# A change to a kernel

A Trainium2 kernel in raw Bass. Each change is traced through the code before it is run; then its result is given, and at the end why.

## The kernel

This version passes the check below. Parts that the changes do not touch are left out, as marked.

~~~python
import numpy as np
import concourse.bass as bass
from concourse import mybir
F32 = mybir.dt.float32
F32R = mybir.dt.float32r
I32 = mybir.dt.int32
ALU = mybir.AluOpType
ACT = mybir.ActivationFunctionType
AX_X = mybir.AxisListType.X
P = 128
BATCH, SEQ, DM = 4, 256, 512
TOK = BATCH * SEQ
TT = TOK // P
KM = DM // P
HALF = 512
D_IN, N_ST, K_CONV, RANK = 1024, 16, 4, 32
KI = D_IN // P
# ... lines 18 to 21 left out
HEADS, GROUPS, HD = 32, 8, 128
HPG = HEADS // GROUPS
QT = SEQ // P
# ... lines 25 to 29 left out
C_ID, C_COS, C_SIN = 0, P, P + SEQ
C_COSK, C_SINK, C_MASK, C_END = P + 2 * SEQ, P + 3 * SEQ, P + 4 * SEQ, 2 * P + 4 * SEQ
V_CW = 0
# ... lines 33 to 38 left out
KB = 1024
class Places:
    def __init__(self, nc, tag, start, end):
        self.nc, self.tag, self.at, self.end = nc, tag, start, end
    def __call__(self, name, shape, dt=F32):
# ... lines 44 to 48 left out
class Stretches:
    def __init__(self, nc, *stretches):
        self.places = [Places(nc, f"stretch{i}", a, b) for i, (a, b) in enumerate(stretches)]
    def __call__(self, name, shape, dt=F32):
        size = int(np.prod(shape[1:])) * 4
        for p in self.places:
            if p.at + size <= p.end:
                return p(name, shape, dt)
        raise ValueError(f"no room for {name}")
# ... lines 58 to 66 left out
def at_least(eng, sem, value):
    if isinstance(value, int) and value <= 0:
        return
    eng.wait_ge(sem, value)
def paired_steps(eng, n, step, head=3, tail=0):
# ... lines 72 to 86 left out
def cols(i, width):
    return bass.ds(i * width, width)
# ... lines 89 to 107 left out
def finish_phase(nc, tag, M, place, K, hidden=None, gate=None, w_raw=None, acc=None,
                 out_scale=None, last_out=None, norm_only=False, ahead=(), x_loads=(), halves=None, next_split=(), next_products=()):
    signals = Signals(nc)
    sem = lambda n: signals(f"{tag}_{n}")
# ... lines 112 to 132 left out
    small = place("small", [P, 2, 32])
    tmp = place("tmp", [P, DM])
    xn = [place(f"xn{i}", [P, DM]) for i in range(2)]
    ident = M.const[:, C_ID:C_ID + P]
    ps_y = [M.ps[:, 2 * i + 1, :] for i in range(2)]
# ... lines 138 to 391 left out
def widen_phase(nc, tag, M, place, F, kind, raw_dram, base_dram=None, hidden=None,
                x_conv=None, gate=None, scales=None, coeff=None, second=None, diff=None, raw=None, base=None, ahead=(), next_w=None, begun=None):
    signals = Signals(nc)
    sem = lambda n: signals(f"{tag}_{n}")
# ... lines 396 to 415 left out
        at, held = place.at, F * DM * 4
# ... lines 417 to 419 left out
        place.at = at + held
# ... lines 421 to 423 left out
        M.next_halves = [next_wh[:, k, :] for k in range(F)], [next_wl[:, k, :] for k in range(F)]
        M.next_range = at, at + held
# ... lines 426 to 430 left out
    ps = [[M.ps[:, 4 * s + 2 * a:4 * s + 2 * a + 2, :].rearrange("p a c -> p (a c)") for a in range(2)] for s in range(2)]
    with nc.Block() as block:
# ... lines 433 to 547 left out
        def _(dve):
# ... lines 549 to 551 left out
            def whole(f, s):
                at_least(dve, w_sign, f + 1)
                for a, lo, hi in ((0, 0, WC // 2), (1, WC // 2, WC), (2, WC, RC)):
                    src = full[s][:, lo:hi]
                    dst = second[0][:, bass.ds(f, 1), :].rearrange("p a c -> p (a c)") if a == 2 else src
                    ins = nc.vector.scalar_tensor_tensor(dst, src, coeff[:, a:a + 1], base[s][:, lo:hi], ALU.mult, ALU.add)
                ins.then_inc(w_full, 1)
            def step(f, s):
# ... lines 560 to 567 left out
                if kind == "ssm":
                    m = mid[s][:, :].rearrange("p (b t) -> p b t", b=BATCH)
                    src = ps[s][0].rearrange("p (b t) -> p b t", b=BATCH)
                    for j in range(1, K_CONV):
                        at_least(dve, tap, 4 * f + j)
                        nc.vector.scalar_tensor_tensor(m[:, :, j:SEQ], src[:, :, 0:SEQ - j],
                                                       M.vec[:, bass.ds(f * K_CONV + V_CW + K_CONV - 1 - j, 1)],
                                                       m[:, :, j:SEQ], ALU.mult, ALU.add).then_inc(tap, 1)
                else:
# ... lines 577 to 579 left out
                    nc.vector.scalar_tensor_tensor(hidden[:, bass.ds(f, 1), :].rearrange("p a c -> p (a c)"), ps[s][1],
                                                   sc, mid[s % len(mid)][:, :], ALU.mult, ALU.mult).then_inc(second_done, 1)
# ... lines 582 to 586 left out
            if kind != "ssm":
                dve.wait_ge(second_done, F)
# ... lines 589 to 606 stand in the diff
    bm_in, cm_in, raw_ready, squared, mean_ready, eps_added = (sem("bm_in"), sem("cm_in"), sem("raw_ready"), sem("squared"),
                                                               sem("mean_ready"), sem("eps_added"))
    rooted, inverse, normed, kept, stored = sem("rooted"), sem("inverse"), sem("normed"), sem("kept"), sem("bc_stored")
    a_exp, a_done, pad_zero, pre = sem("a_exp"), sem("a_done"), sem("pad_zero"), sem("pre")
# ... lines 611 to 617 stand in the diff
    log1p = M.scratch32
    ps_b = M.ps[:, 0:2, :].rearrange("p a (c q) -> p (a c) q", q=P)
    ps_x = M.ps[0:NX, 0:2, :].rearrange("p a c -> p (a c)")
    ps_m = M.ps[0:NX, 2:4, :].rearrange("p a c -> p (a c)")
    ps_dt = [M.ps[:, 4 + i, :] for i in range(4)]
    size_act_by = lambda i: sum(j <= i for j in SIZE_ACT)
    size_dve_by = lambda i: i + 1 - size_act_by(i)
    bias = lambda f: M.vec[:, V_BDT + f:V_BDT + f + 1]
# ... lines 626 to 700 stand in the diff
                nc.gpsimd.tensor_tensor(flat_x[:, cols(s, SEQ)], flat_x[:, cols(s, SEQ)], flat_gate[:, cols(s, SEQ)],
# ... lines 702 to 783 stand in the diff
                nc.scalar.activation(log_part(h, f), ps_dt[i % 4], ACT.Abs, bias=bias(f)).then_inc(size_act, 1)
            def decline(i):
                h, f = i // KI, i % KI
                if i in SIZE_ACT:
                    act.wait_ge(size_act, size_act_by(i))
                    nc.scalar.activation(log_part(h, f), log_part(h, f), ACT.Exp, scale=-1.0).then_inc(exped, 1)
# ... lines 790 to 796 left out
            for h in range(2):
                act.wait_ge(raw_ready, h + 1)
                nc.scalar.activation(sq[:, halves[h]], ps_x[:, halves[h]], ACT.Square).then_inc(squared, 1)
                nc.scalar.activation(raw[:, halves[h]], ps_x[:, halves[h]], ACT.Copy).then_inc(kept, 1)
# ... lines 801 to 805 left out
                decline(i - 1)
            decline(KI - 1)
# ... lines 808 to 814 stand in the diff
                decline(i)
            act.wait_ge(exped, PIECES)
            act.wait_ge(positive, PIECES)
            for i, f in enumerate(LOG_ORDER):
                at_least(act, dt_done, i - 1)
# ... lines 820 to 862 stand in the diff
                    dve.wait_ge(size_act, size_act_by(i))
                else:
                    dve.wait_ge(pre, i + 1)
                part = dt[:, 2 * h:2 * h + 2, f * SEQ:(f + 1) * SEQ]
                drawn = ps_dt[i % 4].rearrange("p (b t) -> p b t", t=SEQ)
                nc.vector.tensor_scalar(part, drawn, bias(f), 0.0, ALU.add, ALU.max).then_inc(positive, 1)
                if i not in SIZE_ACT:
                    dve.wait_ge(positive, i + 1)
                    nc.vector.scalar_tensor_tensor(log_part(h, f).rearrange("p (b t) -> p b t", t=SEQ), part, -2.0, drawn,
                                                   ALU.mult, ALU.add).then_inc(size_dve, 1)
            def mean_eps(h):
                dve.wait_ge(mean_ready, h + 1)
                nc.vector.tensor_scalar(sq[:, halves[h]], ps_m[:, halves[h]], RMS_EPS, None, ALU.add).then_inc(eps_added, 1)
# ... lines 876 to 883 left out
            nc.vector.tensor_scalar(M.vec[:, V_AL:V_D], M.vec[:, V_AL:V_D], -1.0, None, ALU.mult).then_inc(a_done, 1)
# ... lines 885 to 891 left out
            dve.wait_ge(positive, PIECES)
            for i, f in enumerate(LOG_ORDER):
                dve.wait_ge(logged, i + 1)
# ... lines 895 to 954 stand in the diff
            for h in range(2):
                for k in range(KI):
                    if h == 1 and k == 2:
                        mean(0)
                    mm = nc.tensor.matmul(ps_x[:, halves[h]], wx[:, k, :], x_conv[:, 2 * h:2 * h + 2, k * SEQ:(k + 1) * SEQ],
                                          start=(k == 0), stop=(k == KI - 1))
                mm.then_inc(raw_ready, 1)
            mean(1)
            pe.wait_ge(pad_zero, 1)
            for i in range(PIECES):
# ... lines 965 to 967 left out
                if i == KI + 1:
                    for t in range(TT):
                        mm = nc.tensor.transpose(ps_b[:, t, :], ssm[:, t * P:(t + 1) * P], ident)
                    mm.then_inc(b_flipped, 1)
# ... lines 972 to 975 left out
                nc.tensor.matmul(ps_dt[i % 4], wdt[:, f * P:(f + 1) * P], ssm[:, halves[h]], start=True, stop=True).then_inc(pre, 1)
            pe.wait_ge(b_kept, 1)
            flip(0, 0)
            pe.wait_ge(diag_first, QT)
# ... lines 980 to 987 stand in the diff
    sem = lambda n: signals(f"kv_{n}")
    R = ROPE_HALF
    NF, VC = 3 * KM, GROUPS * HD
    BUFS = 4
# ... lines 992 to 995 left out
    RING = 3
# ... lines 997 to 1002 left out
    rows, total, coeff_done = sem("diff_rows"), sem("diff_total"), sem("coeff_done")
# ... lines 1004 to 1007 left out
    table = lambda c: M.const[:, c:c + SEQ].rearrange("p (b t) -> p b t", b=1).broadcast_to((P, BATCH, SEQ))
    ps = [M.ps[:, 2 * s:2 * s + 2, :].rearrange("p a c -> p (a c)") for s in range(BUFS)]
# ... lines 1010 to 1015 left out
    with nc.Block() as block:
        @block.sync
        def _(sp):
            for it, (kind, i) in enumerate(items):
# ... lines 1020 to 1022 left out
                src, dst = (w_kv[:, i * KM * P:(i + 1) * KM * P], raw[it % RING][:, 0:KM * P]) if kind == "step" else (w_v[:, i, :], raw[it % RING][:, :])
# ... lines 1024 to 1159 left out
def attention_mlp_phase(nc, M, place, raw, wqh, wql, K, V, acc, wq, wo, w_mlp, b_mlp, hidden, down, mid,
                        mw_raw, mw_base, mwh, mwl, xn, down_halves):
    signals = Signals(nc)
    sem = lambda n: signals(f"att_{n}")
    U = GROUPS * BATCH
    SCALE = float(HD) ** -0.5
# ... lines 1166 to 1169 left out
    flipped, p_hi, p_lo, v_hi, v_lo, summed, o_hi, o_lo, o_prod, added = (
        sem("flipped"), sem("p_hi"), sem("p_lo"), sem("v_hi"), sem("v_lo"), sem("summed"), sem("o_hi"), sem("o_lo"),
        sem("o_prod"), sem("added"))
# ... lines 1173 to 1194 left out
    mx, nm, sums, inv = (place(n, [P, 8]) for n in ("mx", "nm", "sums", "inv"))
    small = place("ln", [P, TT, 22])
    ident = M.const[:, C_ID:C_ID + P]
    ps_q = M.ps[:, 0:2, :].rearrange("p a c -> p (a c)")
    s0 = M.ps[:, 2, :].rearrange("p (h k) -> p h k", h=HPG)
    s1 = M.ps[:, 3:5, :].rearrange("p a (h k) -> p (a h) k", k=SEQ)
    X = [M.ps[:, 5 + i, :] for i in range(3)]
    turned_p = [M.ps[:, 2 + i, :] for i in range(3)]
    ps_t = [M.ps[:, i % 2, :] for i in range(TT)]
    HALVES = ((0, 0, 2, 3), (1, 0, 4, 7), (0, 1, 5, 6), (1, 1, 2, 3))
# ... lines 1205 to 1231 left out
            def load(g):
                if not isinstance(g, int):
                    sp.wait_ge(wo_lo, g)
                    sp.dma_start(raw[:, :], wq[:, cols(g, KM * QC)]).then_inc(raw_in, 16)
                at_least(sp, wq_lo, g)
                sp.dma_start(raw[:, :], wo[:, cols(g, HPG * DM)]).then_inc(raw_in, 16)
# ... lines 1238 to 1352 left out
            def body(g, b):
                if more(g, b):
                    queries(*after(g, b))
                behind = (g, b - 1) if b > 0 else (g - 1, BATCH - 1)
                any_behind = b > 0 or not (isinstance(g, int) and g == 0)
                early = HPG if ending(g, b, BATCH - 1) else HPG // 2
                if any_behind:
                    output(*behind, 0)
                    output(*behind, 1, 0, early)
                flips(g, b)
                if any_behind and early < HPG:
                    output(*behind, 1, early)
                attend(g, b)
                if more(g, b):
                    scores(*after(g, b))
# ... lines 1368 to 1473 left out
            def body(g, b):
                v = g * BATCH + b
                if more(g, b):
                    turn(*after(g, b))
                if b == 2 and not (isinstance(g, int) and g == GROUPS - 1):
                    query_weights(g + 1)
                if ending(g, b, 1):
                    difference_sign(0)
                if ending(g, b, 2):
                    y_norm(0)
                    y_norm(1)
                    mlp_high(0)
                at_least(act, summed, v * 2)
                for i in range(3):
                    act.wait_ge(flipped, v * 3 + i + 1)
                    nc.scalar.activation(ph[:, i, :], turned_p[i], ACT.Copy).then_inc(p_hi, 1)
                if ending(g, b, BATCH - 1):
                    x_norm(0)
                    x_norm(1)
                at_least(act, o_prod, v * QT)
                for t, x in ((0, X[2]), (1, X[0])):
                    act.wait_ge(summed, v * 2 + t + 1)
                    nc.scalar.activation(oh[t], x, ACT.Copy).then_inc(o_hi, 1)
                    if ending(g, b, BATCH - 1) and t == 0:
                        y_norm(2)
                if more(g, b):
                    values_high(*after(g, b))
                if b == 0:
                    output_weights(g)
                if more(g, b):
                    exps(*after(g, b))
                if ending(g, b, 2):
                    difference_sign(1)
# ... lines 1507 to 1572 left out
            def body(g, b):
                if ending(g, b, 2):
                    y_scale(0)
                if more(g, b):
                    sine(*after(g, b))
                if b == 2 and not (isinstance(g, int) and g == GROUPS - 1):
                    pool.wait_ge(q_done, g * BATCH + b + 2)
                    query_weights(g + 1)
                if b == 0:
                    output_weights(g)
                if ending(g, b, 0):
                    difference(0)
                if ending(g, b, 2):
                    pool.wait_ge(q_done, U)
                    residual(0)
                    residual(1)
                    mlp_low(0)
                    difference(1)
# ... lines 1591 to 1697 left out
            def keep(f):
                dve.wait_ge(prod, 2 * f - 2)
                dve.wait_ge(gated, f - 1)
                nc.vector.scalar_tensor_tensor(hidden[:, f, :], ps_m[f % 2][1], 1.0, mid[:, :], ALU.mult, ALU.mult).then_inc(kept, 1)
# ... lines 1702 to 1705 left out
            def body(g, b):
                v = g * BATCH + b
                last = ending(g, b, BATCH - 1)
                behind = not (isinstance(v, int) and v == 0) and not last
                if more(g, b):
                    cosine(*after(g, b))
                if behind:
                    accumulate(v - 1, (b - 1) % BATCH, 0)
                for i in range(3):
                    dve.wait_ge(p_hi, v * 3 + i + 1)
                    nc.vector.tensor_tensor(pl[:, i, :], turned_p[i], f32(ph[:, i, :]), ALU.subtract).then_inc(p_lo, 1)
                if last:
                    x_shift(0)
                    y_moments_of(1)
                    whole(1)
                    y_shift(1)
                if more(g, b):
                    rotate(*after(g, b))
                if behind:
                    accumulate(v - 1, (b - 1) % BATCH, 1)
                for t, x in ((0, X[2]), (1, X[0])):
                    dve.wait_ge(o_hi, v * 2 + t + 1)
                    nc.vector.tensor_tensor(ol[t], x, f32(oh[t]), ALU.subtract).then_inc(o_lo, 1)
                if more(g, b):
                    values_low(*after(g, b))
                    maxima(*after(g, b))
                if ending(g, b, 1):
                    y_moments_of(0)
                    whole(0)
                    y_shift(0)
                if ending(g, b, 2):
                    whole_down(0)
                    for t in range(QT):
                        accumulate(v, b, t)
                if more(g, b):
                    probabilities(*after(g, b))
                if ending(g, b, 2):
                    x_moments_of(0)
# ... lines 1744 to 1790 left out
def program(nc, D, out, stop_after=None, taps=None):
    M = type("Memory", (), {})()
    M.ps = nc.alloc_psum_tensor("psum", [P, 8, HALF], F32)
    base = (nc.sbuf_base + 31) // 32 * 32
    end = nc.sbuf_usable_end // 32 * 32
    resident = Places(nc, "res", base, base + 6 * KB)
    M.const = resident("const", [P, C_END])
    M.ones = resident("ones", [P, P])
    M.half = resident("half", [P, 1])
    M.diff_sums = resident("diff_sums", [P, 3, N_SUMS])
    M.row_sums = resident("row_sums", [P, 3])
    M.coeff = resident("coeff", [P, 3])
    z = resident.at
    at = lambda tag, kb: Places(nc, tag, z + kb * KB, end)
    M.x = at("tok", 0)("x", [P, TT, DM])
    opnd = at("opnd", 16)
    M.xh, M.xl = opnd("xh", [P, KM, TOK], F32R), opnd("xl", [P, KM, TOK], F32R)
    M.scratch32 = at("scratch", 16)("s", [P, 8 * TOK])
    mamba = at("ssm", 48)
    x_conv = mamba("x_conv", [P, BATCH, KI * SEQ])
    gate = mamba("gate", [P, BATCH, KI * SEQ])
    dt = mamba("dt", [P, BATCH, KI * SEQ])
    M.vec = mamba("vec", [P, V_END])
    free = (mamba.at - z + KB - 1) // KB
    par = at("par", free)
# ... lines 1816 to 1825 stand in the diff
    sc = [gu("gate_s", [P, F0]), gu("up_s", [P, F0])]
    kv = Places(nc, "kvr", end - 12 * KB, end)
# ... lines 1828 to 1836 left out
    finish_phase(nc, "n0", M, at("n0", free), 0, norm_only=True,
                 x_loads=[(t, M.x[:, t:u, :], tokens[:, t:u, :]) for t, u in ((1, 2), (2, 4), (4, TT))],
                 ahead=step_weights(in_raw, D["w_in"], 2 * KM * P) + [(M.vec[:, :], D["vec"]), (M.const[:, P:], D["const"][:, P:])])
    if stop_after == "n0": return M
    widen_phase(nc, "in", M, ssm_in, KI, "ssm", D["w_in"], x_conv=x_conv, gate=gate, raw=in_raw,
# ... lines 1842 to 1848 stand in the diff
    hidden = mlp("hidden", [P, F0, TOK])
    down_at = mlp.at
    down = mlp("down", [P, F0, DM], I32)
    down_low = Places(nc, "down_low", down_at, mlp.at)("wl", [P, F0, DM], F32R)
    scale_row = mlp("down_s", [P, DM])
    mlp0 = mlp.at
# ... lines 1855 to 1861 stand in the diff
                 next_products=[(4 * i + 2 * a, i, part(mi_wh[i], a), part(mi_wl[i], a)) for i in range(2) for a in range(2)],
                 ahead=step_weights(gu_raw, D["w_gu"], 2 * KM * P) + [(sc[0][:, :], D["gate_s"]), (sc[1][:, :], D["up_s"]),
                                                                        (down[:, :, :], D["w_down"]),
# ... lines 1865 to 1882 left out
    K, V = att("k", [P, GROUPS, TOK]), att("v", [P, TT, GROUPS * HD])
    M.K, M.V, M.ch = K, V, ch
# ... lines 1885 to 1888 left out
    place = Stretches(nc, (z + 64 * KB, z + 80 * KB), (z + 144 * KB, z + 176 * KB), (query.at, end))
# ... lines 1890 to 1902 left out
    last = Stretches(nc, (z + 16 * KB, z + 48 * KB), (z + 82 * KB, z + 100 * KB), (z + 176 * KB, z + 196 * KB))
# ... lines 1904 to 1966 left out
    D = {n: nc.dram_tensor(f"in_{n}", v.shape, mybir.dt.from_np(v.dtype), kind="ExternalInput").ap() for n, v in arrays.items()}
    D["bc"] = nc.dram_tensor("bc_rows", (BATCH, 2 * N_ST, SEQ), F32).ap()
# ... lines 1969 to 1972 left out
~~~

## The check

Each version is built for the chip and then run in the instruction-level simulator with its race detector on. The run must end, and the outputs must be finite and agree with the reference within bounds. A version can fail by a data race, a semaphore race, a deadlock, NaN or inf, wrong values, a read of memory that it has not written, or a refusal by the build. The simulator fills memory that was never written with NaN and refuses most reads of bytes that still belong to an earlier tile.

## Change 1, to the kernel above

~~~diff
--- before.py
+++ after.py
@@ -589,18 +589,22 @@
             if diff is not None:
                 dve.wait_ge(next_lo, F)
     signals.close()
-def scan_phase(nc, M, place, par, x_conv, gate, dt, bc_dram, bm, cm, b_turned, diag, w_next, w_next_dram, wx, wdt, block_mean):
+def scan_phase(nc, M, place, par, x_conv, gate, dt, bc_dram, bm, cm, b_turned, diag, more_decay, w_next, w_next_dram, wx, wdt, block_mean):
     signals = Signals(nc)
     sem = lambda n: signals(f"scan_{n}")
-    NH, QUADS, NC = N_ST // 2, 4, 2
+    NC, PAIRS, SLOTS, OWN = 2, 7, 3, 2
+    NT = NC * PAIRS
+    OWN_AT = (1, 4)
+    BANK, DECAY = (0, 1, 2, 3, 0, 4, 2, 3, 1, 4, 0, 3, 2, 4), (0, 1, 2, 0, 1, 2, 0, 1, 2, 3, 0, 1, 2, 3)
     CW = NC * SEQ
     HW = 2 * CW
     TILES = BATCH * KI
     w_in = sem("next_weight_in")
-    b_in, c_in = [sem("b_in0"), sem("b_in1")], [sem("c_in0"), sem("c_in1")]
-    c_own_in = [sem("c_own_in0"), sem("c_own_in1")]
+    b_in, c_in = sem("b_in"), [sem(f"c_in{h}") for h in range(SLOTS)]
+    c_own_in = [sem(f"c_own_in{i}") for i in range(OWN)]
     heads_zero, u_ready, u_flipped, u_turned = sem("heads_zero"), sem("u_ready"), sem("u_flipped"), sem("u_turned")
     inflow_pool, inflow_pe, decayed, scanned = sem("inflow_pool"), sem("inflow_pe"), sem("decayed"), sem("scanned")
+    decayed_first, y_copied, y_back = sem("decayed_first"), sem("y_copied"), sem("y_back")
     weighted, weighted_pool = sem("weighted"), sem("weighted_pool")
     summed, summed_pool, finished, skip_ready = sem("summed"), sem("summed_pool"), sem("finished"), sem("skip_ready")
     gated = sem("gated")
@@ -611,7 +615,7 @@
     size_act, size_dve, positive, exped = sem("magnitude_act"), sem("magnitude_dve"), sem("positive"), sem("exped")
     logged, dt_done, b_flipped, b_kept, diag_first = (sem("logged"), sem("dt_done"), sem("b_flipped"), sem("b_kept"),
                                                       sem("diag_first"))
-    B_OWN = RANK + NH
+    B_OWN = RANK + NC
     PIECES, LOG_ORDER = 2 * KI, (6, 0, 1, 7, 2, 3, 4, 5)
     SIZE_ACT = tuple(range(KI)) + (KI + 2, KI + 5)
     raw, sq, ssm = par("raw", [NX, TOK]), par("sq", [NX, TOK]), par("ssm", [P, TOK])
@@ -626,75 +630,81 @@
     ps_log = [M.ps[:, 1 + 4 * i:3 + 4 * i, :].rearrange("p a c -> p (a c)") for i in range(2)]
     log_part = lambda h, f: log1p[:, f * TOK + h * HALF:f * TOK + (h + 1) * HALF]
     halves = [slice(h * HALF, (h + 1) * HALF) for h in range(2)]
-    diag_made = [sem("diag_made0"), sem("diag_made1")]
-    shared = [[M.scratch32[:, (2 * r + h) * HW:(2 * r + h + 1) * HW] for h in range(2)] for r in range(2)]
-    own = [M.scratch32[:, 4 * HW + i * CW:4 * HW + (i + 1) * CW] for i in range(QUADS)]
-    small = [M.scratch32[:, 6 * HW + i * SEQ:6 * HW + (i + 1) * SEQ] for i in range(6)]
-    u, xd, ut = small[0:2], small[2:4], small[4:6]
-    decay_shared = [M.ps[:, 1 + i, :] for i in range(2)]
-    decay_own = [M.scratch32[:, 7 * HW + CW:8 * HW], place("decay", [P, CW])[:, :]]
-    state = [M.ps[:, 3 + i, :] for i in range(QUADS)]
+    diag_made = sem("diag_made")
+    slot = [[M.scratch32[:, r * HW:(r + 1) * HW] for r in range(2)]] + [[M.scratch32[:, h * HW:(h + 1) * HW]] * 2 for h in (2, 3)]
+    own = [M.scratch32[:, 4 * HW + i * CW:4 * HW + (i + 1) * CW] for i in range(OWN)]
+    small = [M.scratch32[:, 6 * HW + i * SEQ:6 * HW + (i + 1) * SEQ] for i in range(7)]
+    u, ut, xd, y_kept = small[0:2], small[2:4], small[4:6], small[6]
+    decay_first = M.ps[:, 1, :]
+    decay = [M.scratch32[:, 5 * HW + i * CW:5 * HW + (i + 1) * CW] for i in range(2)] + [d[:, :] for d in more_decay]
+    state = [M.ps[:, b, :] for b in (3, 4, 2, 5, 6)]
     by_state = lambda ap: ap.rearrange("p (n t) -> p n t", t=SEQ)
     ident = M.const[:, C_ID:C_ID + P]
-    ps_y = [M.ps[:, 7 * i, 0:SEQ] for i in range(2)]
-    ps_u = [M.ps[:, 7 * i, SEQ:HALF] for i in range(2)]
+    ps_y = M.ps[:, 7, 0:SEQ]
+    ps_u, ps_back = M.ps[:, 0, 0:SEQ], M.ps[:, 0, SEQ:HALF]
     flat_x = x_conv[:, :, :].rearrange("p b c -> p (b c)")
     flat_dt = dt[:, :, :].rearrange("p b c -> p (b c)")
     flat_gate = gate[:, :, :].rearrange("p b c -> p (b c)")
-    quarter = lambda r, i: shared[r][i // 2][:, (i % 2) * CW:(i % 2 + 1) * CW]
+    half_slot = lambda r, x: slot[x // 2][r][:, (x % 2) * CW:(x % 2 + 1) * CW]
+    state_of = lambda r, p: state[BANK[r * PAIRS + p]]
+    decay_of = lambda r, p: decay[DECAY[r * PAIRS + p]]
+    slot_of = {0: 1, 2: 2, 3: 3, 5: 4, 6: 5}
+    PLACE = tuple(range(PAIRS))
+    STATES_OF = tuple(NC * slot_of[p] if p in slot_of else 4 * SLOTS + NC * OWN_AT.index(p) for p in range(PAIRS))
+    def last_use(table, s, r, p):
+        i = r * PAIRS + p
+        j = max(k for k in range(-len(table), i) if table[k] == table[i])
+        return s - r + j // PAIRS, j % PAIRS
+    def scans_by(s, p):
+        return s * (PAIRS + 1) + p + 2
     weights = lambda n, k: cm[:, n:n + k, :].rearrange("p n t -> p (n t)")
     def pairs(eng, body):
-        body(0, 0, False)
-        with eng.Fori(1, KI // 2 - 1) as j:
-            body(0, j, False)
-        body(0, KI // 2 - 1, True)
-        with eng.Fori(1, BATCH - 1) as b:
-            with eng.Fori(0, KI // 2 - 1) as j:
+        for b in range(BATCH):
+            if b == 0:
+                body(0, 0, False)
+            with eng.Fori(int(b == 0), KI // 2 - 1) as j:
                 body(b, j, False)
             body(b, KI // 2 - 1, True)
-        with eng.Fori(0, KI // 2 - 1) as j:
-            body(BATCH - 1, j, False)
-        body(BATCH - 1, KI // 2 - 1, True)
     def final(b, r, switch):
-        return switch and r == 1 and isinstance(b, int) and b == BATCH - 1
+        return switch and r == 1 and b == BATCH - 1
     with nc.Block() as block:
         @block.sync
         def _(sp):
-            def rows(b, dst, n):
-                return dst, bc_dram[bass.ds(b, 1), n:n + 4, :].broadcast_to((P, 4, SEQ))
+            def rows(b, dst, n, k):
+                return dst, bc_dram[b:b + 1, n:n + k, :].broadcast_to((P, k, SEQ))
             def load(b):
-                for h in range(2):
-                    sp.wait_ge(inflow_pool, b * 2 * KI - 1 + h)
-                    sp.dma_start(*rows(b, bm[:, 4 * h:4 * h + 4, :], 4 * h)).then_inc(b_in[h], 16)
-                for h in range(2):
-                    sp.wait_ge(weighted, b * KI * QUADS - 2 + 2 * h)
-                    sp.dma_start(*rows(b, cm[:, NH + 4 * h:NH + 4 * h + 4, :], N_ST + NH + 4 * h)).then_inc(c_own_in[h], 16)
-                    sp.wait_ge(weighted_pool, b * KI * 2 - 1 + h)
-                    sp.dma_start(*rows(b, cm[:, 4 * h:4 * h + 4, :], N_ST + 4 * h)).then_inc(c_in[h], 16)
+                sp.wait_ge(inflow_pool, b * KI)
+                sp.dma_start(*rows(b, bm[:, :, :], 0, NC)).then_inc(b_in, 16)
+                for h in range(SLOTS):
+                    sp.wait_ge(weighted_pool, b * KI * SLOTS - 2 + h)
+                    sp.dma_start(*rows(b, cm[:, 4 * h:4 * h + 4, :], N_ST + 4 * h, 4)).then_inc(c_in[h], 16)
+                    if h < OWN:
+                        sp.wait_ge(weighted, b * KI * OWN - 1 + h)
+                        n = 4 * SLOTS + NC * h
+                        sp.dma_start(*rows(b, cm[:, n:n + NC, :], N_ST + n, NC)).then_inc(c_own_in[h], 16)
             sp.wait_ge(normed, 2)
             for b in range(BATCH):
                 sp.dma_start(bc_dram[b, :, :], ssm[RANK:NX, b * SEQ:(b + 1) * SEQ]).then_inc(stored, 16)
             sp.wait_ge(stored, 16 * BATCH)
-            sp.dma_start(bm[:, :, :], bc_dram[0:1, 0:NH, :].broadcast_to((P, NH, SEQ))).then_inc(bm_in, 16)
+            sp.dma_start(bm[:, :, :], bc_dram[0:1, 0:NC, :].broadcast_to((P, NC, SEQ))).then_inc(bm_in, 16)
             sp.dma_start(cm[:, :, :], bc_dram[0:1, N_ST:2 * N_ST, :].broadcast_to((P, N_ST, SEQ))).then_inc(cm_in, 16)
-            sp.wait_ge(pre, PIECES)
-            sp.wait_ge(b_flipped, 1)
+            for b in range(1, BATCH):
+                load(b)
+            sp.wait_ge(scanned, (BATCH - 1) * KI * (PAIRS + 1))
+            sp.wait_ge(u_ready, (BATCH - 1) * KI + 1)
             sp.dma_start(w_next[:, :, :], w_next_dram).then_inc(w_in, 16)
-            with sp.Fori(1, BATCH) as b:
-                load(b)
             sp.wait_ge(w_in, 16)
         @block.gpsimd
         def _(pool):
             def drive(s, r):
-                at_least(pool, inflow_pool, s * 2 - 2)
                 at_least(pool, u_flipped, s - 1)
                 nc.gpsimd.tensor_tensor(u[r], flat_dt[:, cols(s, SEQ)], flat_x[:, cols(s, SEQ)], ALU.mult).then_inc(u_ready, 1)
-            def inflow(s, r, h, b):
-                at_least(pool, b_in[h], b * 16)
-                at_least(pool, summed_pool, s * 2 - 3 + h)
+            def inflow(s, r, b):
+                at_least(pool, b_in, b * 16)
+                at_least(pool, summed_pool, (s - 2) * SLOTS + 1)
                 pool.wait_ge(u_ready, s + 1)
-                nc.gpsimd.tensor_tensor(by_state(shared[r][h]), bm[:, 4 * h:4 * h + 4, :],
-                                        u[r].rearrange("p (a t) -> p a t", a=1).broadcast_to((P, 4, SEQ)),
+                nc.gpsimd.tensor_tensor(by_state(half_slot(r, 0)), bm[:, :, :],
+                                        u[r].rearrange("p (a t) -> p a t", a=1).broadcast_to((P, NC, SEQ)),
                                         ALU.mult).then_inc(inflow_pool, 1)
             def gating(s):
                 pool.wait_ge(finished, s + 1)
@@ -702,82 +712,96 @@
                                         ALU.mult).then_inc(gated, 1)
             def weigh(s, r, h, b):
                 at_least(pool, c_in[h], b * 16)
-                pool.wait_ge(scanned, s * 2 * QUADS + 4 * h + 3)
-                nc.gpsimd.tensor_tensor(shared[r][h], shared[r][h], weights(4 * h, 4), ALU.mult).then_inc(weighted_pool, 1)
+                pool.wait_ge(scanned, scans_by(s, (0, 3, 6)[h]))
+                nc.gpsimd.tensor_tensor(slot[h][r], slot[h][r], weights(4 * h, 4), ALU.mult).then_inc(weighted_pool, 1)
             def body(b, j, switch):
                 for r in range(2):
                     s = b * KI + j * 2 + r
                     nb = b + 1 if switch and r == 1 else b
+                    first = isinstance(s, int) and s == 0
                     last = final(b, r, switch)
+                    if not first:
+                        weigh(s - 1, 1 - r, 2, b - 1 if isinstance(s, int) and s % KI == 0 else b)
                     if not last:
                         drive(s + 1, 1 - r)
                     weigh(s, r, 0, b)
                     if not last:
-                        inflow(s + 1, 1 - r, 0, nb)
-                    if not (isinstance(s, int) and s == 0):
+                        inflow(s + 1, 1 - r, nb)
+                    weigh(s, r, 1, b)
+                    if not first:
                         gating(s - 1)
-                    weigh(s, r, 1, b)
-                    if not last:
-                        inflow(s + 1, 1 - r, 1, nb)
             pool.wait_ge(b_kept, 1)
             for t in range(QT):
-                nc.gpsimd.tensor_tensor(diag[:, t, :, :], ident.rearrange("p (a q) -> p a q", a=1).broadcast_to((P, NH, P)),
-                                        b_turned[:, t * NH:(t + 1) * NH].rearrange("p (n a) -> p n a", a=1).broadcast_to((P, NH, P)),
+                nc.gpsimd.tensor_tensor(diag[0][:, t, :, :], ident.rearrange("p (a q) -> p a q", a=1).broadcast_to((P, NT, P)),
+                                        b_turned[:, t * NT:(t + 1) * NT].rearrange("p (n a) -> p n a", a=1).broadcast_to((P, NT, P)),
                                         ALU.mult).then_inc(diag_first, 1)
             pool.wait_ge(dt_done, 2)
             drive(0, 0)
             pool.wait_ge(bm_in, 16)
-            inflow(0, 0, 0, 0)
-            pool.wait_ge(dt_done, 3)
-            inflow(0, 0, 1, 0)
+            inflow(0, 0, 0)
             pool.wait_ge(dt_done, KI)
             pool.wait_ge(cm_in, 16)
             pairs(pool, body)
+            weigh(TILES - 1, 1, 2, BATCH - 1)
             gating(TILES - 1)
             pool.wait_ge(gated, TILES)
         @block.scalar
         def _(act):
-            def finish(s, r):
-                act.wait_ge(summed_pool, s * 2 + 2)
-                nc.scalar.activation(flat_x[:, cols(s, SEQ)], ps_y[r], ACT.Copy).then_inc(finished, 1)
+            def keep(s):
+                act.wait_ge(summed_pool, (s + 1) * SLOTS)
+                at_least(act, y_back, s)
+                nc.scalar.activation(y_kept, ps_y, ACT.Copy).then_inc(y_copied, 1)
+            def finish(s):
+                act.wait_ge(y_back, s + 1)
+                nc.scalar.activation(flat_x[:, cols(s, SEQ)], ps_back, ACT.Copy).then_inc(finished, 1)
             def turn(s, r):
                 act.wait_ge(u_flipped, s + 1)
-                nc.scalar.activation(ut[r], ps_u[r], ACT.Copy).then_inc(u_turned, 1)
+                nc.scalar.activation(ut[r], ps_u, ACT.Copy).then_inc(u_turned, 1)
             def skip(s, r):
                 nc.scalar.activation(xd[r], flat_x[:, cols(s, SEQ)], ACT.Identity,
                                      scale=M.vec[:, bass.ds(s + V_D, 1)]).then_inc(skip_ready, 1)
-            def decays(s, bank, first):
+            def decays(s, bank, first, signal):
                 for n in range(NC):
                     ins = nc.scalar.activation(by_state(bank)[:, n, 1:SEQ], flat_dt[:, bass.ds(s * SEQ + 1, SEQ - 1)], ACT.Exp,
                                                scale=M.vec[:, bass.ds(s * N_ST + V_AL + first + n, 1)])
-                ins.then_inc(decayed, 1)
-            def diagonals(s, h, b):
-                act.wait_ge(inflow_pe, s * QUADS + 2 * h + 2)
-                for t in range(QT):
-                    for n in range(4):
-                        ins = nc.scalar.activation(diag[:, t, 4 * h + n, :], ident, ACT.Identity,
-                                                   scale=b_turned[:, bass.ds((b * QT + t) * NH + 4 * h + n, 1)])
-                ins.then_inc(diag_made[h], 1)
+                ins.then_inc(signal, 1)
+            def decay_start(s):
+                at_least(act, scanned, scans_by(s - 1, -1))
+                decays(s, decay_first, 0, decayed_first)
+            def decay_pair(s, r, p):
+                at_least(act, scanned, scans_by(*last_use(DECAY, s, r, p)))
+                decays(s, decay_of(r, p), STATES_OF[p], decayed)
+            def diagonals(b, p):
+                if not isinstance(p, int) or p < PAIRS:
+                    at_least(act, inflow_pe, (b - 1) * KI * PAIRS)
+                    for t in range(QT):
+                        for n in range(NC):
+                            ins = nc.scalar.activation(diag[b % 2][:, t, bass.ds(p * NC + n, 1), :].rearrange("p a q -> p (a q)"), ident,
+                                                       ACT.Identity, scale=b_turned[:, bass.ds((b * QT + t) * NT + p * NC + n, 1)])
+                    ins.then_inc(diag_made, 1)
             def body(b, j, switch):
                 for r in range(2):
                     s = b * KI + j * 2 + r
                     first = isinstance(s, int) and s == 0
                     last = final(b, r, switch)
-                    renew = switch and r == 1 and not last
-                    for i in range(QUADS):
-                        at_least(act, scanned, s * 2 * QUADS + 2 * i - 3)
-                        decays(s, decay_shared[i % 2], 2 * i)
-                        at_least(act, scanned, s * 2 * QUADS + 2 * i - 2)
-                        decays(s, decay_own[i % 2], NH + 2 * i)
-                        if i == 2 and renew:
-                            diagonals(s, 0, b + 1)
+                    decay_pair(s, r, 3)
+                    decay_pair(s, r, 4)
                     if not first:
-                        finish(s - 1, 1 - r)
+                        keep(s - 1)
                     if not last:
                         turn(s + 1, 1 - r)
+                    decay_pair(s, r, 5)
+                    decay_pair(s, r, 6)
+                    if not first:
+                        finish(s - 1)
+                    if not last:
+                        decay_start(s + 1)
                         skip(s + 1, 1 - r)
-                    if renew:
-                        diagonals(s, 1, b + 1)
+                    if b < BATCH - 1:
+                        diagonals(b + 1, j * 2 + r)
+                    if not last:
+                        for p in range(3):
+                            decay_pair(s + 1, 1 - r, p)
             def magnitude(i):
                 h, f = i // KI, i % KI
                 act.wait_ge(pre, i + 1)
@@ -808,7 +832,7 @@
             for i in range(KI, PIECES):
                 if i == KI + 2:
                     act.wait_ge(b_flipped, 1)
-                    nc.scalar.activation(b_turned[:, :].rearrange("p (i n) -> p i n", n=NH), ps_b[:, :, B_OWN:B_OWN + NH],
+                    nc.scalar.activation(b_turned[:, :].rearrange("p (i n) -> p i n", n=NT), ps_b[:, :, B_OWN:B_OWN + NT],
                                          ACT.Copy).then_inc(b_kept, 1)
                 if i + 1 in SIZE_ACT:
                     magnitude(i + 1)
@@ -820,43 +844,47 @@
                 nc.scalar.activation(ps_log[i % 2], log1p[:, f * TOK:(f + 1) * TOK], ACT.Ln, bias=1.0).then_inc(logged, 1)
             act.wait_ge(a_done, 1)
             act.wait_ge(b_kept, 1)
-            act.wait_ge(heads_zero, 4)
+            act.wait_ge(heads_zero, 5)
             skip(0, 0)
             turn(0, 0)
             act.wait_ge(dt_done, KI)
+            decay_start(0)
+            for p in range(3):
+                decay_pair(0, 0, p)
             pairs(act, body)
-            finish(TILES - 1, 1)
+            keep(TILES - 1)
+            finish(TILES - 1)
         @block.vector
         def _(dve):
-            def recur_shared(s, r, i):
-                if i % 2 == 0:
-                    dve.wait_ge(inflow_pool, s * 2 + i // 2 + 1)
-                dve.wait_ge(decayed, s * 2 * QUADS + 2 * i + 1)
-                nc.vector.tensor_tensor_scan(quarter(r, i), decay_shared[i % 2], quarter(r, i), 0.0,
-                                             ALU.mult, ALU.add).then_inc(scanned, 1)
-            def recur_own(s, i):
-                dve.wait_ge(inflow_pe, s * QUADS + i + 1)
-                dve.wait_ge(decayed, s * 2 * QUADS + 2 * i + 2)
-                nc.vector.tensor_tensor_scan(state[i], decay_own[i % 2], state[i], 0.0,
-                                             ALU.mult, ALU.add).then_inc(scanned, 1)
+            def recur_first(s, r):
+                dve.wait_ge(inflow_pool, s + 1)
+                dve.wait_ge(decayed_first, s + 1)
+                nc.vector.tensor_tensor_scan(half_slot(r, 0), decay_first, half_slot(r, 0), 0.0, ALU.mult, ALU.add).then_inc(scanned, 1)
+            def recur(s, r, p):
+                dve.wait_ge(inflow_pe, s * PAIRS + p + 1)
+                dve.wait_ge(decayed, s * PAIRS + p + 1)
+                out = state_of(r, p)
+                if p in slot_of:
+                    h = slot_of[p] // 2
+                    at_least(dve, summed_pool, (s - (2 if h == 0 else 1)) * SLOTS + h + 1)
+                    out = half_slot(r, slot_of[p])
+                nc.vector.tensor_tensor_scan(out, decay_of(r, p), state_of(r, p), 0.0, ALU.mult, ALU.add).then_inc(scanned, 1)
             def weigh_ready(s, i, b):
-                at_least(dve, summed, s * QUADS + i - 3)
-                if i % 2 == 0:
-                    at_least(dve, c_own_in[i // 2], b * 16)
-            def weigh(s, i):
-                dve.wait_ge(scanned, s * 2 * QUADS + 2 * i + 2)
-                nc.vector.tensor_tensor(own[i], state[i], weights(NH + 2 * i, 2), ALU.mult).then_inc(weighted, 1)
+                at_least(dve, summed, (s - 1) * OWN + i + 1)
+                at_least(dve, c_own_in[i], b * 16)
+            def weigh(s, r, i):
+                dve.wait_ge(scanned, scans_by(s, OWN_AT[i]))
+                nc.vector.tensor_tensor(own[i], state_of(r, OWN_AT[i]), weights(4 * SLOTS + NC * i, NC), ALU.mult).then_inc(weighted, 1)
             def body(b, j, switch):
                 for r in range(2):
                     s = b * KI + j * 2 + r
-                    for i in range(QUADS):
-                        recur_shared(s, r, i)
-                        if i > 0:
-                            weigh(s, i - 1)
-                        elif not (isinstance(s, int) and s == 0):
-                            weigh(s - 1, QUADS - 1)
-                        weigh_ready(s, i, b)
-                        recur_own(s, i)
+                    recur_first(s, r)
+                    for p in range(PAIRS):
+                        if p - 1 in OWN_AT:
+                            weigh_ready(s, OWN_AT.index(p - 1), b)
+                        recur(s, r, p)
+                        if p - 1 in OWN_AT:
+                            weigh(s, r, OWN_AT.index(p - 1))
             def floor(i):
                 h, f = i // KI, i % KI
                 if i in SIZE_ACT:
@@ -895,60 +923,86 @@
                 part = dt[:, :, f * SEQ:(f + 1) * SEQ]
                 nc.vector.tensor_tensor(part, by_batch(ps_log[i % 2]), part, ALU.add).then_inc(dt_done, 1)
             dve.wait_ge(dt_done, KI)
-            for d in decay_shared + decay_own:
+            dve.wait_ge(cm_in, 16)
+            for d in [decay_first] + decay:
                 nc.vector.memset(by_state(d)[:, :, 0:1], 0.0).then_inc(heads_zero, 1)
-            dve.wait_ge(heads_zero, 4)
-            dve.wait_ge(cm_in, 16)
+            dve.wait_ge(heads_zero, 5)
             pairs(dve, body)
-            weigh(TILES - 1, QUADS - 1)
         @block.tensor
         def _(pe):
             def flip(s, r):
                 pe.wait_ge(u_ready, s + 1)
-                at_least(pe, finished, s - 1)
+                at_least(pe, u_turned, s)
+                at_least(pe, finished, s - 2)
                 for t in range(QT):
-                    mm = nc.tensor.transpose(ps_u[r][:, t * P:(t + 1) * P], u[r][:, t * P:(t + 1) * P], ident)
+                    mm = nc.tensor.transpose(ps_u[:, t * P:(t + 1) * P], u[r][:, t * P:(t + 1) * P], ident)
                 mm.then_inc(u_flipped, 1)
-            def inflow(s, r, i, b):
-                if i % 2 == 0:
-                    at_least(pe, diag_made[i // 2], b)
+            def inflow(s, r, p, b):
+                if p == 0:
+                    at_least(pe, diag_made, b * PAIRS)
                     pe.wait_ge(u_turned, s + 1)
-                at_least(pe, weighted, s * QUADS + i - 3)
+                s0, p0 = last_use(BANK, s, r, p)
+                if p0 in OWN_AT:
+                    at_least(pe, weighted, s0 * OWN + OWN_AT.index(p0) + 1)
+                else:
+                    at_least(pe, scanned, scans_by(s0, p0))
                 for t in range(QT):
-                    mm = nc.tensor.matmul(by_state(state[i])[:, :, t * P:(t + 1) * P], ut[r][:, t * P:(t + 1) * P],
-                                          diag[:, t, 2 * i:2 * i + 2, :], start=True, stop=True)
+                    mm = nc.tensor.matmul(by_state(state_of(r, p))[:, :, t * P:(t + 1) * P], ut[r][:, t * P:(t + 1) * P],
+                                          diag[b % 2][:, t, NC * PLACE[p]:NC * (PLACE[p] + 1), :], start=True, stop=True)
                 mm.then_inc(inflow_pe, 1)
-            def sums(r, part, stop=False):
-                for n in range(part.shape[1] // SEQ):
-                    mm = nc.tensor.matmul(ps_y[r], ident, part[:, n * SEQ:(n + 1) * SEQ], start=False,
-                                          stop=stop and (n + 1) * SEQ == part.shape[1])
+            def add(part, start=False, stop=False):
+                for t in range(QT):
+                    mm = nc.tensor.matmul(ps_y[:, t * P:(t + 1) * P], part[:, t * P:(t + 1) * P], ident,
+                                          start=start and t == 0, stop=stop and t == QT - 1, is_transpose=True)
                 return mm
-            def shared_sums(s, r, h):
-                pe.wait_ge(weighted_pool, s * 2 + h + 1)
-                sums(r, shared[r][h], stop=h == 1).then_inc(summed_pool, 1)
+            def begin(s, r):
+                pe.wait_ge(skip_ready, s + 1)
+                at_least(pe, y_copied, s)
+                add(xd[r], start=True)
+            def slot_sums(s, r, h):
+                pe.wait_ge(weighted_pool, s * SLOTS + h + 1)
+                for n in range(2 * NC):
+                    mm = add(slot[h][r][:, n * SEQ:(n + 1) * SEQ], stop=h == SLOTS - 1 and n == 2 * NC - 1)
+                mm.then_inc(summed_pool, 1)
+            def own_sums(s, i):
+                pe.wait_ge(weighted, s * OWN + i + 1)
+                for n in range(NC):
+                    mm = add(own[i][:, n * SEQ:(n + 1) * SEQ])
+                mm.then_inc(summed, 1)
+            def back(s):
+                pe.wait_ge(y_copied, s + 1)
+                at_least(pe, finished, s)
+                pe.wait_ge(u_turned, min(s + 3, TILES) if isinstance(s, int) else s + 3)
+                for t in range(QT):
+                    mm = nc.tensor.transpose(ps_back[:, t * P:(t + 1) * P], y_kept[:, t * P:(t + 1) * P], ident)
+                mm.then_inc(y_back, 1)
             def body(b, j, switch):
                 for r in range(2):
                     s = b * KI + j * 2 + r
                     nb = b + 1 if switch and r == 1 else b
                     first = isinstance(s, int) and s == 0
                     last = final(b, r, switch)
-                    for i in range(QUADS):
-                        if i == 1 and not last:
-                            flip(s + 1, 1 - r)
-                        if i < 2:
-                            inflow(s, r, i + 2, b)
-                        elif not last:
-                            inflow(s + 1, 1 - r, i - 2, nb)
-                        if i == 0:
-                            if not first:
-                                shared_sums(s - 1, 1 - r, 1)
-                            at_least(pe, finished, s - 1)
-                            pe.wait_ge(skip_ready, s + 1)
-                            nc.tensor.matmul(ps_y[r], ident, xd[r], start=True, stop=False)
-                        pe.wait_ge(weighted, s * QUADS + i + 1)
-                        sums(r, own[i]).then_inc(summed, 1)
-                        if i == 2:
-                            shared_sums(s, r, 0)
+                    inflow(s, r, 3, b)
+                    if not first:
+                        own_sums(s - 1, 1)
+                    inflow(s, r, 4, b)
+                    if not first:
+                        slot_sums(s - 1, 1 - r, 2)
+                    if not last:
+                        flip(s + 1, 1 - r)
+                    inflow(s, r, 5, b)
+                    begin(s, r)
+                    if not first:
+                        back(s - 1)
+                    inflow(s, r, 6, b)
+                    slot_sums(s, r, 0)
+                    own_sums(s, 0)
+                    if not last:
+                        inflow(s + 1, 1 - r, 0, nb)
+                        inflow(s + 1, 1 - r, 1, nb)
+                    slot_sums(s, r, 1)
+                    if not last:
+                        inflow(s + 1, 1 - r, 2, nb)
             def mean(h):
                 pe.wait_ge(squared, h + 1)
                 nc.tensor.matmul(ps_m[:, halves[h]], block_mean[:, :], sq[:, halves[h]], start=True, stop=True).then_inc(mean_ready, 1)
@@ -980,8 +1034,11 @@
             inflow(0, 0, 0, 0)
             inflow(0, 0, 1, 0)
             pe.wait_ge(dt_done, KI)
+            inflow(0, 0, 2, 0)
             pairs(pe, body)
-            shared_sums(TILES - 1, 1, 1)
+            own_sums(TILES - 1, 1)
+            slot_sums(TILES - 1, 1, 2)
+            back(TILES - 1)
     signals.close()
 def key_value_phase(nc, M, place, spare, raw, wh, wl, K, V, ch, cl, w_kv, w_v, wq_raw, wqh, wql, wq):
     signals = Signals(nc)
@@ -1816,10 +1873,12 @@
     wx, wdt, block_mean = par("wx", [P, KI, NX]), par("wdt", [P, D_IN]), par("block_mean", [NX, NX])
     ssm_in = at("in", free + 8)
     in_raw = [ssm_in(f"raw{i}", [P, 2 * KM * P]) for i in range(2)]
-    w_res = at("w_out", free)("w", [P, KI, DM])
+    w_res = at("w_out", 116)("w", [P, KI, DM])
     scan_places = at("scan", free + 19)
-    bm, cm = scan_places("bm", [P, N_ST // 2, SEQ]), scan_places("cm", [P, N_ST, SEQ])
-    b_turned, diag = scan_places("b_turned", [P, TT * N_ST // 2]), scan_places("diag", [P, QT, N_ST // 2, P])
+    bm, cm = scan_places("bm", [P, 2, SEQ]), scan_places("cm", [P, N_ST, SEQ])
+    b_turned = scan_places("b_turned", [P, TT * (N_ST - 2)])
+    diag = scan_places("diag", [P, QT, N_ST - 2, P]), at("diag_odd", free)("diag", [P, QT, N_ST - 2, P])
+    more_decay = [at("decays", free + 15 + 2 * i)(f"decay{i}", [P, HALF]) for i in range(2)]
     top = 190
     gu = at("gu", top)
     gu_raw = [gu(f"raw{i}", [P, 2 * KM * P], I32) for i in range(2)]
@@ -1842,7 +1901,7 @@
                 ahead=[(wx[:, :, :], D["w_x"]), (wdt[:, :], D["w_dt"]), (block_mean[:, :], D["block_mean"])])
     M.x_conv, M.gate, M.dt = x_conv, gate, dt
     if stop_after == "in": return M
-    scan_phase(nc, M, scan_places, par, x_conv, gate, dt, D["bc"], bm, cm, b_turned, diag, w_res, D["w_out"], wx, wdt, block_mean)
+    scan_phase(nc, M, scan_places, par, x_conv, gate, dt, D["bc"], bm, cm, b_turned, diag, more_decay, w_res, D["w_out"], wx, wdt, block_mean)
     if stop_after == "scan": return M
     tile_of = lambda a: (lambda t, s: a[:, t // QT, :].rearrange("p (d c) -> p d c", d=KI)[:, :, s * P:(s + 1) * P])
     mlp = at("mlp0", 48)
@@ -1855,7 +1914,7 @@
     wide = at("mi_w", top - 16)
     mi_wh, mi_wl = [[wide(f"{n}{i}", [P, 2, KM, P], F32R) for i in range(2)] for n in ("wh", "wl")]
     part = lambda w, a: (lambda k: w[:, a, k, :])
-    finish_phase(nc, "fa", M, Stretches(nc, (z + 80 * KB, down_at), (mlp0, z + free * KB), (z + (free + 16) * KB, z + (top - 16) * KB), (gu.at, end)), KI,
+    finish_phase(nc, "fa", M, Stretches(nc, (z + 80 * KB, down_at), (z + 132 * KB, z + (top - 16) * KB), (gu.at, end)), KI,
                  hidden=tile_of(x_conv), w_raw=w_res,
                  next_split=[(gu_raw[i][:, 0:2 * KM * P],) + tuple(w[i][:, :, :, :].rearrange("p a k o -> p (a k o)") for w in (mi_wh, mi_wl))
                              for i in range(2)],
~~~

### Trace

1. Hunks in diff order.
- Scan header: `NC, PAIRS, SLOTS, OWN = 2, 7, 3, 2`, `NT` = 14, rotation tables `BANK` and `DECAY`, new semaphores `decayed_first`, `y_copied`, `y_back`.
- `B_OWN` moves from RANK+8 to RANK+2.
- Layout: `slot`, `own`, `small` and the first two of `decay` in scratch, the other two from `more_decay`; `decay_first` in bank 1; `state` in banks 3, 4, 2, 5, 6; `ps_y` in bank 7; `ps_u` and `ps_back` in bank 0; tables `slot_of`, `PLACE`, `STATES_OF`.
- Sync: loads by `NC` and 4 rows; `w_next` waits on `scanned` and `u_ready`.
- Pool: one half-slot inflow, three weighings.
- Scalar: `keep`, `finish`, decays, `diagonals` in a second buffer.
- Vector: one first scan and seven pair scans, two weighings.
- Tensor: transposed sums into bank 7, `back`.
- Program: `w_res` at 116 KB, `bm`, `b_turned`, two `diag`, `more_decay`, finish stretches.

2. Scan counts. Each tile does `recur_first` and seven `recur`, so 8 increments. `scans_by(s, p)` = 8s+p+2 is the count after pair p; p = -1 gives 8s+1, after the first. `last_use` at r=0, p=3: i=3, bank index 3, previous k = -3, which gives tile s-1, p=4. That pair is in `OWN_AT`, so the wait is `weighted` >= 2(s-1)+2. Correct. At r=1, p=0: i=7, previous k=3, same-bank pair 3 of the tile before; `scanned` covers it.

3. Could the engines block one another? At tile s, PE `inflow(s,3)` needs weigh (s-1,1), which follows recur (s-1,5). `inflow(s,4)` at r=0 needs scan (s,0), whose inflow and decay were issued in the previous body. `slot_sums(s-1, ., 2)` needs Pool's first instruction of body s, which needs scan (s-1,6). ACT's `keep(s-1)` waits `summed_pool` 3s, met there; its two earlier decays need scans (s,0) and (s,1). `back(s-1)` waits `u_turned` s+2, supplied by `turn(s+1)` right after `keep(s-1)`. At the end, `min(s + 3, TILES)` holds it at 32. At r=1, `inflow(s+1,0)` reuses pair 3's bank and `inflow(s+1,2)` pair 5's; both scans need only sums already issued. No cycle.

4. Slots. `recur` into slot 0 waits `(s-2)*3+1`, into slots 1 and 2 `(s-1)*3+h+1`; the first are double-buffered by r, the others single. Pool weighs after pairs 0, 3, 6: slot 0 holds first+p0, slot 1 p2+p3, slot 2 p5+p6. Complete.

5. Reloads. For b=1: `bm` waits `inflow_pool` 8, tiles 0 to 7 all read. `cm` part h waits `weighted_pool` 22+h, the count after tile 7's weigh h. Own rows wait `weighted` 15+h. Exact.

6. Bank 0 is shared by `ps_u` and `ps_back`, PE writing and ACT reading. The Trainium skill's PSUM page treats two engines on one bank and quadrant as a collision even at disjoint columns. `flip(s+1)` waits `finished` s-1 (the read of `ps_back` for s-2) and `u_turned` s+1. `back(s-1)` waits for `turn(s+1)` and `finished` s-1. Both directions are closed.

7. Bank 7: `add` starts only at t=0; the second half finds its bits clear and overwrites, later ones add. The PSUM page's never-accumulates rule names 1- and 2-byte transposes; these are fp32. `begin(s)` waits `y_copied` s. Two transpositions, here and in `back`, cancel.

8. Overlaid memory. `diag_odd` and `more_decay` lie on `par` tensors, `ssm` included. ACT reaches them after `heads_zero` 5 (one plus four memsets), and DVE's memsets follow `dt_done` 8 and `cm_in` 16, by which time the projections and the stored rows are finished. `w_res` at 116 to 132 KB lies in dt at 112 to 144, where tiles 0 to 23 fill 112 to 136. The DMA waits `scanned` 192 and `u_ready` 25, so those tiles are read. The size of the MLP tensors rests on `F0`, whose line is left out.

9. Even and odd `diag`: `diagonals(b+1, p)` runs for p = 0..6, seven increments, and waits `inflow_pe` 56b, so batch b-1 is done with that buffer. PE waits `7b` at pair 0. Ordered.

10. Do A, B and C of a pair belong to the same states? `STATES_OF` works out as p0: 2, p1: 12, p2: 4, p3: 6, p4: 14, p5: 8, p6: 10. Decays take `STATES_OF[p]`. C agrees: own 0 (p1) takes `weights(12, 2)`, own 1 (p4) `weights(14, 2)`, slot 1 (p2, p3) takes 4 to 7, slot 2 takes 8 to 11.

11. B: `b_turned` copies columns `B_OWN:B_OWN + NT` in order, so entry n is state 2+n. The Pool build of `diag[0]` and ACT's `diagonals` both keep that order: block q holds states 2+2q and 3+2q. `inflow` reads `NC * PLACE[p]` with `PLACE = tuple(range(PAIRS))`. So p1 gets B of states 4, 5 with decay and C of 12, 13; p2 gets B 6, 7 with 4, 5; p3 B 8, 9 with 6, 7; p4 B 10, 11 with 14, 15; p5 B 12, 13 with 8, 9; p6 B 14, 15 with 10, 11. Only p0 matches.

12. Might the columns come permuted? Before the change, state group NH+2i used B column RANK+NH+2i, decay column NH+2i and C row NH+2i, all in one order, and the host arrays have no hunk. `bm` and `cm` are still loaded in that order. Nothing permutes B alone, and matching would need block 5 for p1, 1 for p2, 2 for p3, 6 for p4.

13. Twelve of sixteen states therefore multiply B of one state by decay and C of another, in every tile of every batch. All values stay finite, every byte is written, and no wait depends on them. No race or stall was found ahead of it. The forecast is a complete run whose outputs disagree with the reference, because `PLACE` does not follow `STATES_OF`.

Verdict before the run: it gives wrong values (chance of passing: 4 in 100).

### Result

The version deadlocked.

~~~text
DeadlockException: Deadlock detected!
simulate(): machine quiescent with 21 timeline(s) still parked — deadlock:
  Core 0: SP waits for PL, PL waits for SP.
  The program has branches, so an instruction said to be still to come may never run.
  Core 0: SP is stuck at I-1015 (DMACopy, kernel.py:680): scan_weighted_pool (Sem119) is 23 and must be >= 24. PL I-1219 (TensorTensor, kernel.py:716) would add 1, but comes 1 instruction after I-14668, where PL is stuck; 36 more instructions would add to it.
  Core 
~~~

## Trying a fix

SP, in `load(1)` at h=2, waits for scan_weighted_pool 24 and sees 23. The missing increment is PL's third weighing of tile 7, first in the body of tile 8. Its batch comes from `b - 1 if isinstance(s, int) and s % KI == 0 else b`, but for b >= 1 `pairs` enters j=0 inside `eng.Fori(int(b == 0), KI // 2 - 1)`, so `s` is no int. PL likely therefore waits for `c_in[2]` >= 16, the load SP is holding back; the message is cut and does not print PL's wait. Each batch's first pair must be traced with integers; peeling it in `pairs` lets the existing test work at all three boundaries. Steps 10 to 12 rightly find a second fault, `PLACE` against `STATES_OF`, mended too.

~~~diff
--- before.py
+++ after.py
@@ -650,6 +650,6 @@
     decay_of = lambda r, p: decay[DECAY[r * PAIRS + p]]
     slot_of = {0: 1, 2: 2, 3: 3, 5: 4, 6: 5}
-    PLACE = tuple(range(PAIRS))
     STATES_OF = tuple(NC * slot_of[p] if p in slot_of else 4 * SLOTS + NC * OWN_AT.index(p) for p in range(PAIRS))
+    PLACE = tuple((n - NC) // NC for n in STATES_OF)
     def last_use(table, s, r, p):
         i = r * PAIRS + p
@@ -661,7 +661,6 @@
     def pairs(eng, body):
         for b in range(BATCH):
-            if b == 0:
-                body(0, 0, False)
-            with eng.Fori(int(b == 0), KI // 2 - 1) as j:
+            body(b, 0, False)
+            with eng.Fori(1, KI // 2 - 1) as j:
                 body(b, j, False)
             body(b, KI // 2 - 1, True)
~~~

Tile 8's body now asks `c_in[2]` for count 0, so PL adds the 24th increment and SP loads; tiles 16 and 24 follow alike. Bodies 0, 1 to 2 and 3 still cover every pair once on all engines, so no count moves. `PLACE` becomes (0, 5, 1, 2, 6, 3, 4), matching B to decay and C. The remaining risk is a fault in the new overlays or the accumulating transposes that the stall hid; the printed waits hold when recounted. Chance of passing: 85 in 100.

The patched version passed the check.

The run confirms that the two hunks together pass; it tested neither alone, and nothing was run on a chip. By the code the patch cures the stall and adds no wait. It gives up one loop iteration in each of batches 1 to 3, now written out for every engine that calls `pairs`. "Each batch's first pair must be traced with integers" is false: moving the `c_in[2]` wait after the delayed weighing also serves.

## Why change 1 failed

A load that is released by the end of one batch's work must not be awaited by that same work. Before the change this held by placement: Pool weighed both shared halves of tile s in the body of tile s, so `b` was the tile's own batch and no choice by `isinstance` was needed. The change added a third weighing, placed it one body later and left its batch to that choice.

The second rule is that B, decay and C of a pair must name the same states, so the order of the B blocks and the block index must together agree with `STATES_OF`. Before the change one index `i` served all three for the states whose inflow PE makes.

By the code the two semaphore waits could not be met, so a chip would hang too (not run); the Trainium skill's page on debugging hangs lists unsatisfiable waits as a cause.

The trace in hindsight. Step 3 went wrong. It said Pool's first instruction of body s "needs scan (s-1,6)", left out that weighing's other wait, `at_least(pool, c_in[h], b * 16)`, and closed with "No cycle". Its remark that the two decays before `keep(s-1)` need scans (s,0) and (s,1) holds only at r=0; by `DECAY`, at r=1 they need (s-1,6) and (s,0), which has no part in the hang. Step 5 computed the threshold 22+h and called it "Exact" without asking what the last weighing it counts waits for.

The unchecked assumption was that the `b - 1` arm works at a batch boundary. In the `pairs` of change 1, an int s divisible by 8 occurs only at s = 0, where `first` skips the call, so the arm is never taken.

Step 13's "No race or stall was found ahead of it" falls with step 3. The `PLACE` mismatch of steps 10 to 12 is real by the code, but the hang hid it, and its effect was not run alone.

To carry over. When work on the previous tile is moved into the next tile's body and its batch is chosen by `isinstance(s, int)`, check at the batch boundary whether s is a number or a register. Then test the resulting wait against the reload that waits for that same piece of work.
